# A change to a kernel

A Trainium2 kernel in raw Bass. Each change is traced through the code before it is run; then its result is given, and at the end why.

## The inputs

From the reference program:

~~~python
kernel_name = 'mk_flamingo_gated_d2_seqx_r4_20f384'
~~~

The reference program's inputs, by name, type and shape:

~~~text
x: float32 [16, 256, 256]
ctx_2048: float32 [16, 256, 512]
itok_Bx1_68_817: int32 [16, 1]
g_xattn: float32 [2]
g_ffn: float32 [2]
L0_xattn_b: float32 [256]
L0_ffn_W_qkv: float32 [256, 768]
L0_ffn_b_qkv: float32 [768]
L0_ffn_W_gate: float32 [256, 8]
L0_ffn_b_gate: float32 [8]
L0_ffn_W_experts: float32 [8, 256, 256]
L0_ffn_b_experts: float32 [8, 256]
L1_xattn_w_qkv: float32 [768, 256]
L1_xattn_w_proj: float32 [256, 256]
L1_xattn_b_proj: float32 [256]
L1_ffn_w_qkv: float32 [256, 768]
L1_ffn_w_o: float32 [256, 256]
L1_ffn_g1: float32 [256]
L1_ffn_b1: float32 [256]
L1_ffn_wg: float32 [256, 8]
L1_ffn_w1: float32 [8, 256, 1024]
L1_ffn_bb1: float32 [8, 1024]
L1_ffn_w2: float32 [8, 1024, 256]
L1_ffn_bb2: float32 [8, 256]
L1_ffn_g2: float32 [256]
L1_ffn_b2: float32 [256]
~~~

## The kernel

This version passes the check below. Parts that the changes do not touch are left out, as marked.

~~~python
from contextlib import ExitStack
import concourse.bass as bass
from concourse import mybir
F32 = mybir.dt.float32
BF16 = mybir.dt.bfloat16
I32 = mybir.dt.int32
U32 = mybir.dt.uint32
ALU = mybir.AluOpType
ACT = mybir.ActivationFunctionType
AX = mybir.AxisListType
P = 128
B, T, D = 16, 256, 256
H, HD, E = 16, 16, 8
F = 1024
NT = T // P
DC = D // P
FC = F // P
TILES = B * NT
TOPK = 2
SLOT_TILES = TILES * TOPK + E - 1
COLS = SLOT_TILES + 2
ROWS_OUT = B * T * TOPK
PAIRS, QT = B // 2, 2 * NT
LANES = 2
TURNS = B // LANES
G = 2
HG = H // G
QH = 4
VW = 32
SCALE = HD ** -0.5
EPS = 1e-5
MASKED = -1e12
FUTURE = -3e38
PRODUCTS = 6 * HD
BIAS = PRODUCTS + 3
ROWS = BIAS + 3
SINGLES = ((0, 1), (1, 2), (0, 2))
STACK_DMAS = 1 + len(SINGLES)
EXPS = 10
UNITS = ("l0 cross", "l0 self", "l1 joint", "l1 causal")
STAGE_US = {"LOAD": 3, "LN": 6, "XT": 2, "KT": 1, "Q": 2, "K": 2, "SPLIT": 4, "STACKW": 3, "V": 2, "STACKR": 5, "UNBIAS": 0, "GATE": 1, "GEXP": 0,
            "S": 0.8, "M": 1, "MT": 3, "T": 0.8, "PV": 1.5, "OT": 3, "OTT": 3, "PROJ": 3, "STORE": 3}
NEWTON = 3
SUBSTEPS = {"LN": 3 + NEWTON, "TOP": 6}
def attention_steps(l, u, start, fill):
    srcs = 2 if u == 2 else 1
    out, rows_at = [], []
    now = start
    for g in range(G):
        for h in range(g * HG, (g + 1) * HG):
            for s in range(srcs):
                out.append((now, ("S", l, u, (h, s))))
                now += STAGE_US["S"]
        out += [(now, ("M", l, u, g)), (now + STAGE_US["M"], ("MT", l, u, g))]
        rows_at.append(now + STAGE_US["M"] + STAGE_US["MT"])
    now = start
    for g in range(G):
        now = max(now, rows_at[g])
        for h in range(g * HG, (g + 1) * HG):
            for s in range(srcs):
                out.append((now, ("T", l, u, (h, s))))
                now += STAGE_US["T"]
            if h % QH == QH - 1:
                out += [(now + 1.5 * STAGE_US["T"], ("PV", l, u, h // QH)),
                        (now + 1.5 * STAGE_US["T"] + STAGE_US["PV"], ("OT", l, u, h // QH))]
    end = now + 1.5 * STAGE_US["T"] + STAGE_US["PV"] + STAGE_US["OT"]
    out += [(start + (end - start) * (k + 0.5) / len(fill), s) for k, s in enumerate(fill)]
    return sorted(out, key=lambda x: x[0]), end
def lane_steps(l):
    out, now = [], 0
    def follow(*names, u):
        nonlocal now
        for n in names:
            for k in range(SUBSTEPS.get(n, 1)):
                out.append((now, (n, l, u, k)))
                now += STAGE_US[n] / SUBSTEPS.get(n, 1)
    for u in range(4):
        if u == 0:
            follow("LOAD", "KT", "LN", "XT", "SPLIT", "STACKW", "STACKR", u=u)
        else:
            follow("LN", "XT", "K", "Q", "SPLIT", "V", "STACKW", u=u)
            if u == 1:
                follow("GATE", "GEXP", u=u)
            follow("STACKR", u=u)
        fill = []
        if u == 1:
            fill = [("UNBIAS", l, u, 0)] + [("TOP", l, u, k) for k in range(SUBSTEPS["TOP"])] + [("CT", l, u, 0), ("MBIAS", l, u, 0)]
            fill += [("EXPERT", l, u, (t, e)) for t in range(NT) for e in range(0, E, 2)]
        steps, now = attention_steps(l, u, now, fill)
        out += steps
        if u >= 2:
            follow("OTT", "PROJ", u=u)
    follow("STORE", u=3)
    return out
LAG_US = 10
AHEAD = ("LOAD", "LN", "XT", "KT", "SPLIT", "STACKW", "STACKR")
def is_ahead(step):
    return step[0] in AHEAD and step[1:3] == (0, 0)
def merged_steps():
    at = []
    for l in range(LANES):
        steps = lane_steps(l)
        end = steps[-1][0] + STAGE_US["STORE"]
        first = min(t for t, s in steps if not is_ahead(s))
        for k, (t, s) in enumerate(steps):
            if l == 0:
                t += end if is_ahead(s) else 0
                t -= first
            at.append((t + l * LAG_US, l, k, s))
    return [s for *_, s in sorted(at)]
def turn_of(step, turn):
    return turn + 1 if is_ahead(step) else turn
STEPS = merged_steps()
HEAD = [s for s in STEPS if is_ahead(s)]
PRE = ("XT", "KT", "Q", "K", "V", "GATE", "CT", "MBIAS", "EXPERT", "OTT", "PROJ")
def numbered(keys):
    return {k: n for n, k in enumerate(keys)}
S_AT = numbered(s for s in STEPS if s[0] == "S")
T_AT = numbered(s for s in STEPS if s[0] == "T")
EX_AT = {}
for _l in range(LANES):
    EX_AT.update(numbered(s for s in STEPS if s[0] == "T" and s[1] == _l))
M_AT = numbered(s for s in STEPS if s[0] == "M")
PV_AT = numbered(s for s in STEPS if s[0] == "PV")
TR_AT = numbered(s for s in STEPS if s[0] in ("MT", "OT"))
PRE_AT = {}
for _l in range(LANES):
    PRE_AT.update(numbered(s for _, s in lane_steps(_l) if s[0] in PRE))
N_S, N_T, N_M, N_PV, N_TR = len(S_AT), len(T_AT), len(M_AT), len(PV_AT), len(TR_AT)
N_PRE = len(PRE_AT) // LANES
class Steps:
    def __init__(self, eng, sem, turn=0, per_turn=0, passed=None, before=0):
        self.eng, self.sem, self.base, self.n, self.passed = eng, sem, turn * per_turn + before, 0, passed
    def done(self, ins):
        ins.then_inc(self.sem, 1)
        self.n += 1
    def wait(self):
        self.eng.wait_ge(self.sem, self.base + self.n)
    def wait_alone(self):
        self.wait()
        self.stand()
    def stand(self):
        self.eng.sem_inc(self.passed, 1)
RSQRT_GUESS = 0x5F3759DF
DVE_STEPS, DVE_HEAD = 296, 19
POOL_STEPS, POOL_HEAD = 28, 4
ROUTE_STEPS, COMBINE_STEPS = 50, 60
def root_guess(dve, s, var, out, v):
    s.done(dve.tensor_scalar(v, var, EPS, None, ALU.add))
    s.wait()
    s.done(dve.tensor_scalar(out.bitcast(I32), v.bitcast(I32), 1, None, ALU.logical_shift_right))
    s.wait()
    s.done(dve.tensor_scalar(out.bitcast(I32), out.bitcast(I32), -1.0, float(RSQRT_GUESS), ALU.mult, ALU.add))
def root_step(dve, s, out, v, w):
    s.done(dve.tensor_tensor(w, out, out, ALU.mult))
    s.wait()
    s.done(dve.scalar_tensor_tensor(out=w, in0=w, scalar=-0.5, in1=v, op0=ALU.mult, op1=ALU.mult))
    s.wait()
    s.done(dve.scalar_tensor_tensor(out=out, in0=w, scalar=1.5, in1=out, op0=ALU.add, op1=ALU.mult))
def inverse_root(dve, s, var, out, v, w):
    root_guess(dve, s, var, out, v)
    s.wait()
    for _ in range(NEWTON):
        root_step(dve, s, out, v, w)
        s.wait()
def norm_moments(dve, s, src, stats, mv, rstd, root_v, root_w, n):
    for t in range(n):
        s.done(dve.bn_stats(stats[:, t, :], src[:, t, :]))
    s.wait_alone()
    for t in range(n):
        s.done(dve.bn_aggr(mv[:, t, :], stats[:, t, :]))
    s.wait()
    inverse_root(dve, s, mv[:, :, 1], rstd[:, :], root_v[:, :], root_w[:, :])
def layer_norm(dve, s, src, dst, stats, mv, rstd, root_v, root_w, n):
    norm_moments(dve, s, src, stats, mv, rstd, root_v, root_w, n)
    for t in range(n):
        s.done(dve.tensor_scalar(dst[:, t, :], src[:, t, :], mv[:, t, 0:1], rstd[:, t:t + 1], ALU.subtract, ALU.mult))
    s.wait()
def build(nc, x, ctx_in, itok, g_xattn, g_ffn, key_b, w0_qkv, b0_qkv, w0_gate, b0_gate, w0_exp, b0_exp,
          w1x_qkv, w1x_proj, b1x_proj, w1_qkv, w1_o, ln1_g, ln1_b, w1_gate, w_up, b_up, w_down, b_down,
          ln2_g, ln2_b, out):
    dram = lambda name, shape, dt: nc.dram_tensor(name, shape, dt, kind="Internal").ap()
# ... lines 183 to 190 left out
    with keep:
        tanh_g = keep.enter_context(nc.sbuf_tensor("tanh_g", [P, 4], F32))
        ident = keep.enter_context(nc.sbuf_tensor("ident", [P, P], F32))
        attention_phase(nc, locals())
        expert_phase(nc, locals())
def attention_phase(nc, a):
# ... lines 197 to 199 left out
    with own:
        sb = lambda name, shape, dt=F32: own.enter_context(nc.sbuf_tensor(name, shape, dt))
        sem = lambda name: own.enter_context(nc.semaphore(name))
        lanes = range(LANES)
        lsb = lambda name, shape, dt=F32: [sb(f"{name}{l}", shape, dt) for l in lanes]
        lsem = lambda name: [sem(f"{name}{l}") for l in lanes]
# ... lines 206 to 213 left out
        first = sb("first", [P, NT, E])
# ... lines 215 to 222 left out
        mt = [[sb(f"mt{l}{g}", [3 * HG, T], BF16) for g in range(G)] for l in lanes]
        ex = lsb("ex", [P, EXPS, 2 * T])
        ot = [sb(f"ot{k}", [P, T]) for k in range(2)]
# ... lines 226 to 235 left out
        ps = lambda name: own.enter_context(nc.psum_tensor(name, [P, 512], F32))
# ... lines 237 to 242 left out
        w_loaded, small_loaded, raw_loaded, itok_loaded = sem("w_loaded"), sem("small_loaded"), sem("raw_loaded"), sem("itok_loaded")
        consts_ready, setup_step, bias_ready, bias_stored = sem("consts_ready"), sem("setup_step"), sem("bias_ready"), sem("bias_stored")
        raw_turned, raw_copied, tanh_ready, pool_setup = sem("raw_turned"), sem("raw_copied"), sem("tanh_ready"), sem("pool_setup")
        x_loaded, xn_ready, vc_ready, unbiased = lsem("x_loaded"), lsem("xn_ready"), lsem("vc_ready"), lsem("unbiased")
        pre_ready, pre_read = lsem("pre_ready"), lsem("pre_read")
        q_split, k_split, q_stored, k_stored = lsem("q_split"), lsem("k_split"), lsem("q_stored"), lsem("k_stored")
        q_rows, k_rows, max_rows = lsem("q_rows"), lsem("k_rows"), lsem("max_rows")
        s_ready, s_read, t_ready, t_read = sem("s_ready"), sem("s_read"), sem("t_ready"), sem("t_read")
        m_ready, tr_ready, tr_read, pv_ready, pv_read = sem("m_ready"), sem("tr_ready"), sem("tr_read"), sem("pv_ready"), sem("pv_read")
        lg_ready, lg_exp, top_done, h_ready, stored = lsem("lg_ready"), lsem("lg_exp"), lsem("top_done"), lsem("h_ready"), lsem("stored")
        dve_step, pool_done, dve_passed, pool_passed = sem("dve_step"), sem("pool_done"), sem("dve_passed"), sem("pool_passed")
        W_DMAS, SMALL_DMAS, RAW_DMAS, STORES = 5, 8, 2, 2
        raw = ex[0][:, :, :].rearrange("p a b -> p (a b)")[:, 0:8 * D].rearrange("p (r n) -> p r n", n=D)
# ... lines 256 to 347 left out
            def _(act):
                act.wait_ge(small_loaded, 16 * SMALL_DMAS)
                act.activation(tanh_g[:, :], tanh_g[:, :], ACT.Tanh).then_inc(tanh_ready, 1)
                act.sem_inc(t_read, 2)
                act.sem_inc(pv_read, 1)
            @block.tensor
            def _(pe):
                pe.wait_ge(raw_loaded, 16 * RAW_DMAS)
                pe.wait_ge(pool_setup, 4)
                for k in range(8):
                    if k >= 2:
                        pe.wait_ge(raw_copied, k - 1)
                    for c in range(DC):
                        last = pe.transpose(s_ps[k % 2][:, c * P:(c + 1) * P], raw[:, k, c * P:(c + 1) * P], ident[:, :])
                    last.then_inc(raw_turned, 1)
        def o_done(l, u):
            return TR_AT[("OT", l, u, H // QH - 1)] + 2
        def pre_done(step):
            return PRE_AT[step] + 2
        with nc.Block() as block:
            @block.sync
            def _(sp):
                def stages(steps, turn):
                    def wait_all(*pairs):
                        values = [v if isinstance(v, int) else sp.snap(v) for _, v in pairs]
                        for (s, _), v in zip(pairs, values):
                            sp.wait_ge(s, v)
                    for step in steps:
                        it = turn_of(step, turn)
                        name, l, u, k = step
                        if name == "LOAD":
# ... lines 379 to 382 left out
                            for part in range(3):
                                row = one(bias_d)[:, part, :].unsqueeze(1).broadcast_to([1, H, T])
                                sp.dma_start(kc[l][PRODUCTS + part:PRODUCTS + part + 1, :, :], row).then_inc(x_loaded[l], 16)
                        if name == "STACKW":
                            for parts, ready, value, dst, done in ((pk[l], k_split[l], it * 4 + u + 1, k_d[l], k_stored[l]),
                                                                   (pq[l], q_split[l], it * 4 + u + 1, q_d[l], q_stored[l])):
                                wait_all((ready, value))
                                sp.dma_start(dst.rearrange("(c h) d a t -> (h d) c (a t)", c=DC),
                                             parts[:, :, :, :].rearrange("p c a t -> p c (a t)")).then_inc(done, 16)
                        if name == "STACKR":
                            kst = kc if u == 0 else ks
                            for operand, src, stored_, dst, done in ((0, q_d[l], q_stored[l], qs[l], q_rows[l]),
# ... lines 395 to 397 left out
                                for r, parts in enumerate(SINGLES):
                                    sp.dma_start(dst[(3 + r) * HD:(4 + r) * HD, :, :],
                                                 src[:, :, parts[operand], :].rearrange("h d t -> d h t")).then_inc(done, 16)
                        if name == "MT":
                            r = TR_AT[(name, l, u, k)]
                            wait_all((tr_read, it * N_TR + r + 2))
                            for part in range(3):
                                sp.dma_start(qs[l][BIAS + part:BIAS + part + 1, k * HG:(k + 1) * HG, :],
                                             mt[l][k][part * HG:(part + 1) * HG, :]).then_inc(max_rows[l], 16)
                        if name == "STORE":
                            one = lambda d: d[bass.ds(it + l * TURNS, 1)].rearrange("o p t n -> p (o t) n")
                            wait_all((pre_read[l], it * N_PRE + pre_done(("PROJ", l, 3, 0))))
                            sp.dma_start(one(a["x3_d"]), xs[l][:, :, :]).then_inc(stored[l], 16)
                            sp.dma_start(one(a["h_d"]), o[l][:, :, :]).then_inc(stored[l], 16)
                stages(HEAD, -1)
# ... lines 413 to 416 left out
                sp.wait_ge(x_loaded[0], 80 * (TURNS + 1))
                sp.wait_ge(q_rows[0], (TURNS * 4 + 1) * 16 * STACK_DMAS)
                sp.wait_ge(k_rows[0], (TURNS * 4 + 1) * 16 * STACK_DMAS)
            @block.tensor
            def _(pe):
                nc.disable_value_cache = True
                def stages(steps, turn):
                    def begin_pre(step):
                        pe.wait_ge(pre_read[step[1]], it * N_PRE + PRE_AT[step] + 1)
                    def turn_tokens(dst, src):
                        for c in range(DC):
                            for t in range(NT):
                                last = pe.transpose(dst[:, c * T + t * P:c * T + (t + 1) * P], src[:, t, c * P:(c + 1) * P], ident[:, :])
                        return last
                    def project_t(dst, w, at, src):
                        for half in range(DC):
                            for c in range(DC):
                                last = pe.matmul(dst[:, half * T:(half + 1) * T], w[:, c, at + half * P:at + (half + 1) * P],
                                                 src[:, c, :], start=c == 0, stop=c == DC - 1)
                        return last
                    def project(dst, w, src, n):
                        for t in range(NT):
                            for c in range(DC):
                                last = pe.matmul(dst[:, t * n:(t + 1) * n], src[:, c, t * P:(t + 1) * P], w[:, c, :],
                                                 start=c == 0, stop=c == DC - 1)
                        return last
                    for step in steps:
# ... lines 444 to 447 left out
                        if name == "XT":
                            pe.wait_ge(xn_ready[l], it * 4 + u + 1)
                            begin_pre(step)
                            turn_tokens(bank, xn[l]).then_inc(pre_ready[l], 1)
                        elif name == "KT":
                            pe.wait_ge(x_loaded[l], it * 80 + 80)
                            begin_pre(step)
                            turn_tokens(bank, ctx[l]).then_inc(pre_ready[l], 1)
                        elif name in ("Q", "K"):
                            begin_pre(step)
                            project_t(bank, w_of, 0 if name == "Q" else D, xt[l]).then_inc(pre_ready[l], 1)
                        elif name == "V":
                            begin_pre(step)
                            project(bank, w_of[:, :, 2 * D:3 * D], xt[l], D).then_inc(pre_ready[l], 1)
                        elif name == "GATE":
                            begin_pre(step)
                            project(bank, wg0, xt[l], E).then_inc(pre_ready[l], 1)
                        elif name == "CT":
                            pe.wait_ge(top_done[l], it + 1)
# ... lines 467 to 482 left out
                        elif name == "OTT":
                            pe.wait_ge(tr_read, it * N_TR + o_done(l, u))
                            begin_pre(step)
                            turn_tokens(bank, o[l]).then_inc(pre_ready[l], 1)
                        elif name == "PROJ":
                            begin_pre(step)
                            project(bank, wproj if u == 2 else wo, xt[l], D).then_inc(pre_ready[l], 1)
                        elif name == "S":
                            n = S_AT[step]
                            h, src = k
                            if h == 0 and src == 0:
                                pe.wait_ge(q_rows[l], (it * 4 + u + 1) * 16 * STACK_DMAS)
                                pe.wait_ge(k_rows[l], (it * 4 + u + 1) * 16 * STACK_DMAS)
                            pe.wait_ge(s_read, it * N_S + n + 1)
                            dst = s_ps[n % 2]
# ... lines 498 to 517 left out
                                                    mp[l][k][:, t, :, :].rearrange("p a b -> p (a b)"), ident_b[:, :])
                            last.then_inc(tr_ready, 1)
                        elif name == "T":
                            n = T_AT[step]
                            h, src = k
                            if h % HG == 0 and src == 0:
                                pe.wait_ge(max_rows[l], it * 4 * G * 48 + (u * G + h // HG + 1) * 48)
                                if u == 2 and h == 0:
                                    pe.wait_ge(unbiased[l], it + 1)
                            pe.wait_ge(t_read, it * N_T + n + 1)
                            dst = t_ps[n % 2]
                            kst = kc[l] if u == 0 or (u == 2 and src == 0) else ks[l]
                            if u == 3:
# ... lines 531 to 539 left out
                        elif name == "PV":
                            v = PV_AT[step]
                            srcs = 2 if u == 2 else 1
                            slots = {(j, s): ("T", l, u, (k * QH + j, s)) for j in range(QH) for s in range(srcs)}
                            pe.wait_ge(t_read, it * N_T + max(T_AT[s] for s in slots.values()) + 3)
                            if k == 0:
                                if u in (0, 2):
# ... lines 547 to 571 left out
            def _(act):
                def stages(steps, turn):
                    def produced(step):
                        act.wait_ge(pre_ready[step[1]], it * N_PRE + PRE_AT[step] + 1)
                    for step in steps:
                        it = turn_of(step, turn)
# ... lines 578 to 606 left out
                        elif name == "CT":
                            produced(step)
                            act.activation(combt[l][:, :], bank[0:E, 0:T], ACT.Copy).then_inc(pre_read[l], 1)
                        elif name == "GEXP":
                            act.wait_ge(lg_ready[l], it + 1)
                            act.activation(flat(pr[l]), flat(lg[l]), ACT.Exp).then_inc(lg_exp[l], 1)
                        elif name == "MT":
                            act.wait_ge(tr_ready, it * N_TR + TR_AT[step] + 1)
                            act.activation(mt[l][k][:, :], tr_b[0:3 * HG, 0:T], ACT.Copy).then_inc(tr_read, 1)
                        elif name == "T":
                            n = T_AT[step]
                            act.wait_ge(t_ready, it * N_T + n + 1)
                            w = 3 * P if u == 3 else 2 * T
                            act.activation(ex[l][:, EX_AT[step] % EXPS, 0:w], t_ps[n % 2][:, 0:w], ACT.Exp).then_inc(t_read, 1)
                        elif name == "PV":
                            v = PV_AT[step]
                            act.wait_ge(pv_ready, it * N_PV + v + 1)
                            act.activation(ot[v % 2][:, :], pv_ps[:, 0:T], ACT.Copy).then_inc(pv_read, 1)
                stages(HEAD, -1)
                with act.Fori(0, TURNS) as turn:
                    stages(STEPS, turn)
            @block.gpsimd
            def _(pool):
                def stages(steps, turn):
                    s = Steps(pool, pool_done, max(turn, 0) if isinstance(turn, int) else turn, POOL_STEPS, pool_passed, 1 if steps is HEAD else 1 + POOL_HEAD)
                    for step in steps:
                        it = turn_of(step, turn)
                        name, l, u, k = step
                        if name == "LOAD":
                            pool.wait_ge(x_loaded[l], it * 80 + 80)
                            s.wait_alone()
                            s.done(pool.tensor_copy(vc[l][:, :, :, 0:HD], ctx[l][:, :, D:2 * D].rearrange("p t (h d) -> p t h d", h=H)))
                            s.wait()
                            pool.sem_inc(vc_ready[l], 1)
                        elif name == "SPLIT":
                            s.wait()
                            pool.wait_ge(pre_read[l], it * N_PRE + pre_done(("KT" if u == 0 else "K", l, u, 0)))
                            s.done(pool.tensor_tensor(ak[l][:, :, :], ak[l][:, :, :], pk[l][:, :, 2, :], ALU.subtract))
                            s.wait_alone()
                            s.done(pool.tensor_copy(pk[l][:, :, 1, :], ak[l][:, :, :]))
                            s.wait()
# ... lines 648 to 661 left out
            def _(dve):
                def stages(steps, turn):
# ... lines 664 to 666 left out
                    def produced(step):
                        dve.wait_ge(pre_ready[step[1]], it * N_PRE + PRE_AT[step] + 1)
                    for step in steps:
                        it = turn_of(step, turn)
# ... lines 671 to 699 left out
                                for t in range(NT):
                                    last = dve.tensor_scalar(xn[l][:, t, :], xs[l][:, t, :], mv[l][:, t, 0:1], rstd[l][:, t:t + 1],
                                                             ALU.subtract, ALU.mult)
                                    if t < NT - 1:
                                        s.done(last)
                                last.then_inc(xn_ready[l], 1)
                        elif name == "SPLIT":
                            dve.wait_ge(pre_read[l], it * N_PRE + pre_done(("XT" if u == 0 else "Q", l, u, 0)))
                            s.done(dve.tensor_tensor(aq[l][:, :, :], aq[l][:, :, :], pq[l][:, :, 0, :], ALU.subtract))
                            s.wait()
                            s.done(dve.tensor_copy(pq[l][:, :, 1, :], aq[l][:, :, :]))
                            s.wait()
                            dve.tensor_tensor(pq[l][:, :, 2, :], aq[l][:, :, :], pq[l][:, :, 1, :], ALU.subtract).then_inc(q_split[l], 1)
# ... lines 713 to 717 left out
                        elif name == "S":
# ... lines 719 to 722 left out
                            parts = dst.shape[-1]
                            dve.tensor_reduce(dst, s_ps[n % 2][:, 0:w].rearrange("p (a b) -> p a b", a=parts), AX.X, ALU.max).then_inc(s_read, 1)
                        elif name == "M":
                            srcs = 2 if u == 2 else 1
                            hs = slice(k * HG, (k + 1) * HG)
                            dve.wait_ge(s_read, it * N_S + S_AT[("S", l, u, (k * HG + HG - 1, srcs - 1))] + 3)
                            if u == 3:
                                s.done(dve.tensor_copy(mx[l][:, hs, 0], mx3[l][:, hs, 0]))
# ... lines 731 to 739 left out
                            s.wait()
                            dve.tensor_tensor(part[2], mr[:, :, :], part[1], ALU.subtract).then_inc(m_ready, 1)
                        elif name == "OT":
                            dve.wait_ge(tr_ready, it * N_TR + TR_AT[step] + 1)
# ... lines 744 to 746 left out
                            dve.tensor_tensor(o[l][:, :, k * QH * HD:(k + 1) * QH * HD].rearrange("p t (j d) -> p t j d", j=QH), heads[:, :, :, 0:HD],
                                              rden[:, :, :].unsqueeze(3).broadcast_to([P, NT, QH, HD]), ALU.mult).then_inc(tr_read, 1)
                        elif name == "GATE":
                            produced(step)
# ... lines 751 to 789 left out
                        elif name == "MBIAS":
                            produced(step)
                            dve.tensor_copy(flat(moe[l]), bank[:, :]).then_inc(pre_read[l], 1)
                        elif name == "EXPERT":
                            t, e = k
# ... lines 795 to 819 left out
def expert_phase(nc, a):
    keep = ExitStack()
    with keep:
        sb = lambda name, shape, dt=F32: keep.enter_context(nc.sbuf_tensor(name, shape, dt))
        sem = lambda name: keep.enter_context(nc.semaphore(name))
# ... lines 825 to 835 left out
def pair(d, first):
    return d[bass.ds(first, 2)].rearrange("b p t n -> p b (t n)")
def flat_pair(z):
    return z[:, :, :].rearrange("p (b t) n -> p b (t n)", b=2)
def wait_alone(eng, sem, value, passed):
    eng.wait_ge(sem, value)
    eng.sem_inc(passed, 1)
def route(nc, a):
    own = ExitStack()
    with own:
        sb = lambda name, shape, dt=F32: own.enter_context(nc.sbuf_tensor(name, shape, dt))
        sem = lambda name: own.enter_context(nc.semaphore(name))
        ps = lambda name, w=512: own.enter_context(nc.psum_tensor(name, [P, w], F32))
# ... lines 849 to 858 left out
        first = sb("r_first", [P, E]); tile_i = sb("r_tile_i", [P, COLS], I32); tile_f = sb("r_tile_f", [P, COLS])
# ... lines 860 to 864 left out
        CHUNK = DC * QT
        PARTS = TILES // CHUNK
# ... lines 867 to 871 left out
        small, consts, step, passed, first_ready = sem("r_small"), sem("r_consts"), sem("r_step"), sem("r_passed"), sem("r_first_ready")
        loaded, h_ready, turned, ht_copied = ([sem(f"r_{n}{q}") for q in two] for n in ("loaded", "h_ready", "turned", "ht_copied"))
# ... lines 874 to 878 left out
            def _(sp):
                sp.dma_start(g1[:, :], a["ln1_g"].partition_broadcast(P)).then_inc(small, 16)
                sp.dma_start(b1[:, :], a["ln1_b"].partition_broadcast(P)).then_inc(small, 16)
                sp.dma_start(wg1[:, :, :], a["w1_gate"].rearrange("(c p) n -> p c n", p=P)).then_inc(small, 16)
                for q in two:
                    sp.sem_inc(h_stored[q], 16)
                    sp.sem_inc(turned[q], 1)
                    sp.sem_inc(ht_copied[q], 1)
                    sp.sem_inc(g_read[q], 1)
            @block.gpsimd
            def _(pool):
                pool.memset(ones[:, :], 1.0).then_inc(consts, 1)
                pool.memset(before[:, :], 1.0).then_inc(consts, 1)
                pool.iota(tile_i[:, :], pattern=[[1, COLS]], base=0, channel_multiplier=0).then_inc(consts, 1)
                pool.iota(lane_i[:, :], pattern=[[1, P]], base=0, channel_multiplier=0).then_inc(consts, 1)
                pool.iota(name_i[:, :].rearrange("p (b t) -> p b t", b=B), pattern=[[P * NT * TOPK, B], [TOPK, NT]], base=1,
                          channel_multiplier=NT * TOPK).then_inc(consts, 1)
                pool.wait_ge(consts, 5)
                pool.affine_select(out=before[:, :], in_=before[:, :], compare_op=ALU.is_ge, fill=0.0, base=-1,
                                   pattern=[[1, P]], channel_multiplier=-1).then_inc(consts, 1)
            @block.vector
            def _(dve):
                for k in range(E):
                    last = dve.memset(first[:, k:k + 1], float(E - k))
                last.then_inc(first_ready, 1)
                dve.wait_ge(first_ready, 1)
                dve.wait_ge(small, 48)
                dve.wait_ge(consts, 6)
# ... lines 907 to 989 left out
                def then(ins):
                    s.done(ins)
                    s.wait()
# ... lines 993 to 1070 left out
def run_experts(nc, a):
    own = ExitStack()
    with own:
        sb = lambda name, shape, dt=F32: own.enter_context(nc.sbuf_tensor(name, shape, dt))
        sem = lambda name: own.enter_context(nc.semaphore("x_" + name))
        ps = lambda name: own.enter_context(nc.psum_tensor(name, [P, 512], F32))
        ident, expert_of, row_of, dest_of, wup, wdn, bup, bdn = (a[n] for n in ("ident", "expert_of", "row_of", "dest_of", "wup", "wdn", "bup", "bdn"))
        HALF = F // 2
        rows = [sb(f"x_rows{k}", [P, D]) for k in range(2)]; rows_t = sb("x_rows_t", [P, DC, P])
# ... lines 1080 to 1085 left out
        turned, rows_ready, up_ready, pre_ready, act_turned, act_ready, y_ready, y_done = (
            sem(n) for n in ("turned", "rows_ready", "up_ready", "pre_ready", "act_turned", "act_ready", "y_ready", "y_done"))
        loaded, y_stored = ([sem(f"{n}{k}") for k in range(2)] for n in ("loaded", "y_stored"))
        y_free, pool_step, pool_passed = sem("y_free"), sem("pool_step"), sem("pool_passed")
        LAST = SLOT_TILES - 1
        with nc.Block() as block:
            @block.sync
            def _(sp):
                sp.sem_inc(turned, 2)
                sp.sem_inc(rows_ready, 1)
                sp.sem_inc(pre_ready, 2)
                sp.sem_inc(act_ready, 2)
                sp.sem_inc(y_done, 1)
                sp.sem_inc(y_free, 2)
                sp.wait_ge(a["w_loaded"], 16 * (3 * E + 2))
# ... lines 1101 to 1103 left out
                def column(z, n):
                    return z[:, n:n + 1] if isinstance(n, int) else z[:, bass.ds(n, 1)]
                def load(n, k, copies):
                    wait_alone(pool, turned, n + 1, pool_passed)
                    pool.tensor_copy(row_now[k][:, :], column(row_of, n)).then_inc(pool_step, 1)
                    wait_alone(pool, pool_step, copies + 1, pool_passed)
                    pool.indirect_dma_start(rows[k][:, :], None, a["hn_d"].rearrange("b p t n -> (b p t) n"),
                                            bass.IndirectOffsetOnAxis(ap=row_now[k][:, :].bitcast(U32), axis=0)).then_inc(loaded[k], 16)
                def store(n, k, use, copies):
                    wait_alone(pool, y_done, n + 2, pool_passed)
                    pool.tensor_copy(dest_now[k][:, :], column(dest_of, n)).then_inc(pool_step, 1)
                    wait_alone(pool, pool_step, copies + 1, pool_passed)
                    pool.indirect_dma_start(a["y_d"].rearrange("b p t n -> (b p t) n"), bass.IndirectOffsetOnAxis(ap=dest_now[k][:, :], axis=0),
                                            y[k][:, :], None, bounds_check=ROWS_OUT - 1, oob_is_err=False).then_inc(y_stored[k], 16)
                    pool.wait_ge(y_stored[k], use * 16 + 16)
                    pool.sem_inc(y_free, 1)
# ... lines 1120 to 1130 left out
                def expert(n):
                    at = slice(n, n + 1) if isinstance(n, int) else bass.ds(n, 1)
                    return pe.value_load(expert_of[0:1, at], min_val=0, max_val=E - 1)
                def turn(n, k, use):
                    pe.wait_ge(loaded[k], use * 16 + 16)
                    pe.wait_ge(rows_ready, n + 1)
                    for c in range(DC):
                        last = pe.transpose(rt_ps[:, c * P:(c + 1) * P], rows[k][:, c * P:(c + 1) * P], ident[:, :])
                    last.then_inc(turned, 1)
                def up(n, x):
                    pe.wait_ge(rows_ready, n + 2)
                    for h in range(2):
                        pe.wait_ge(pre_ready, n * 2 + h + 1)
                        for c in range(DC):
                            last = pe.matmul(up_ps[h][:, :], rows_t[:, c, :], wup[:, c, bass.ds(x, 1), h * HALF:(h + 1) * HALF].rearrange("p e f -> p (e f)"),
                                             start=c == 0, stop=c == DC - 1)
                        last.then_inc(up_ready, 1)
                def turn_hidden(n):
                    for h in range(2):
                        pe.wait_ge(pre_ready, n * 2 + h + 3)
                        pe.wait_ge(act_ready, n * 2 + h + 1)
                        for f in range(FC // 2):
                            last = pe.transpose(at_ps[h][:, f * P:(f + 1) * P], pre[h][:, f * P:(f + 1) * P], ident[:, :])
                        last.then_inc(act_turned, 1)
                def down(n, x):
                    pe.wait_ge(y_done, n + 1)
                    pe.wait_ge(act_ready, n * 2 + 4)
                    for f in range(FC):
                        h, g = divmod(f, FC // 2)
                        last = pe.matmul(y_ps[:, 0:D], act_t[h][:, g * P:(g + 1) * P], wdn[:, bass.ds(x, 1), f, :].rearrange("p e n -> p (e n)"),
                                         start=f == 0, stop=f == FC - 1)
                    last.then_inc(y_ready, 1)
# ... lines 1163 to 1177 left out
                def copy_rows(n):
                    act.wait_ge(turned, n + 3)
                    act.activation(rows_t[:, :, :].rearrange("p c t -> p (c t)"), rt_ps[:, 0:DC * P], ACT.Copy).then_inc(rows_ready, 1)
                def gelu(n):
                    for h in range(2):
                        act.wait_ge(act_turned, n * 2 + h + 1)
                        act.activation(act_t[h][:, :], at_ps[h][:, :], ACT.Gelu_apprx_tanh).then_inc(act_ready, 1)
# ... lines 1185 to 1194 left out
                def expert(n):
                    at = slice(n, n + 1) if isinstance(n, int) else bass.ds(n, 1)
                    return dve.value_load(expert_of[0:1, at], min_val=0, max_val=E - 1)
                def add_up(n, x):
                    for h in range(2):
                        dve.wait_ge(up_ready, n * 2 + h + 1)
                        dve.tensor_tensor(pre[h][:, :], up_ps[h][:, :], bup[:, bass.ds(x, 1), h * HALF:(h + 1) * HALF].rearrange("p e f -> p (e f)"),
                                          ALU.add).then_inc(pre_ready, 1)
                def add_down(n, k, x):
                    dve.wait_ge(y_free, n + 1)
                    dve.wait_ge(y_ready, n + 1)
                    dve.tensor_tensor(y[k][:, :], y_ps[:, 0:D], bdn[:, bass.ds(x, 1), :].rearrange("p e n -> p (e n)"), ALU.add).then_inc(y_done, 1)
# ... lines 1207 to 1214 left out
def combine(nc, a):
    own = ExitStack()
    with own:
        sb = lambda name, shape, dt=F32: own.enter_context(nc.sbuf_tensor(name, shape, dt))
        two = range(2)
        sems = lambda name: [own.enter_context(nc.semaphore(f"c_{name}{q}")) for q in two]
# ... lines 1221 to 1229 left out
        small, rows_ready, step, passed, sp_passed = (
            own.enter_context(nc.semaphore(f"c_{n}")) for n in ("small", "rows_ready", "step", "passed", "sp_passed"))
        with nc.Block() as block:
            @block.sync
            def _(sp):
                sp.dma_start(g2[:, :], a["ln2_g"].partition_broadcast(P)).then_inc(small, 16)
                sp.dma_start(b2[:, :], a["ln2_b"].partition_broadcast(P)).then_inc(small, 16)
                for q in two:
                    sp.sem_inc(out_stored[q], 32)
            @block.vector
            def _(dve):
                dve.wait_ge(small, 32)
                for z in (g2, b2):
                    dve.tensor_scalar(z[:, :], z[:, :], tanh_g[:, 3:4], None, ALU.mult).then_inc(rows_ready, 1)
                dve.wait_ge(rows_ready, 2)
# ... lines 1245 to 1263 left out
            def _(pool):
                with pool.Fori(0, PAIRS // 2) as it:
                    row = lambda z: z[:, :].unsqueeze(1).broadcast_to([P, QT, D])
                    for q in two:
                        pool.wait_ge(loaded[q], it * 48 + 48)
                        pool.tensor_tensor(xb[q][:, :, :], xb[q][:, :, :], row(b2), ALU.add).then_inc(x_ready[q], 1)
                        pool.wait_ge(x_ready[q], it + 1)
                        pool.sem_inc(passed, 1)
            @block.scalar
            def _(act):
                with act.Fori(0, PAIRS // 2) as it:
                    for q in two:
                        act.wait_ge(moments[q], it + 1)
                        for t in range(QT):
                            last = act.activation(hb[q][:, t, :], hb[q][:, t, :], ACT.Identity, bias=shift[q][:, t:t + 1], scale=rstd[q][:, t:t + 1])
                        last.then_inc(normed[q], 1)
# ... lines 1280 to 1304 left out
_INS = ['x', 'ctx_2048', 'itok_Bx1_68_817', 'g_xattn', 'g_ffn', 'L0_xattn_b', 'L0_ffn_W_qkv', 'L0_ffn_b_qkv', 'L0_ffn_W_gate',
# ... lines 1306 to 1308 left out
def kernel(**inputs):
# ... lines 1310 to 1315 left out
    for name in _INS:
        arr = _np.ascontiguousarray(inputs[name])
        arrays[f"in_{name}"] = arr
        args.append(nc.dram_tensor(f"in_{name}", arr.shape, _mybir.dt.from_np(arr.dtype), kind="ExternalInput").ap())
    args.append(nc.dram_tensor("out_0", [B, T, D], F32, kind="ExternalOutput").ap())
# ... lines 1321 to 1324 left out
~~~

## The check

Each version is built for the chip and then run in the instruction-level simulator with its race detector on. The run must end, and the outputs must be finite and agree with the reference within bounds. A version can fail by a data race, a semaphore race, a deadlock, NaN or inf, wrong values, a read of memory that it has not written, or a refusal by the build. The simulator fills memory that was never written with NaN and refuses most reads of bytes that still belong to an earlier tile. The race detector takes semaphore waits and drains, with what follows from them, as order. Queue order serves between TensorE's matmuls and transposes, except in the row-tile case below; on another engine it does not order a compute instruction's write after an earlier compute instruction's read, whatever the distance. It also counts as data races, when nothing orders them, two engines on one PSUM bank and 32-partition quadrant, reads included; two matmuls from different row tiles of one tiling mode into one bank and quadrant; and two Pool instructions in which different Q7 cores both read or both write the same 16 partitions, the cores being counted from each operand's start partition. A wait on an engine's compute instruction covers its earlier compute instructions. Most reads of SBUF or PSUM bytes last written under another tensor's name are refused, padding included.

## Change 1, to the kernel above

~~~diff
--- before.py
+++ after.py
@@ -38,81 +38,145 @@
 STACK_DMAS = 1 + len(SINGLES)
 EXPS = 10
 UNITS = ("l0 cross", "l0 self", "l1 joint", "l1 causal")
-STAGE_US = {"LOAD": 3, "LN": 6, "XT": 2, "KT": 1, "Q": 2, "K": 2, "SPLIT": 4, "STACKW": 3, "V": 2, "STACKR": 5, "UNBIAS": 0, "GATE": 1, "GEXP": 0,
-            "S": 0.8, "M": 1, "MT": 3, "T": 0.8, "PV": 1.5, "OT": 3, "OTT": 3, "PROJ": 3, "STORE": 3}
+USES = {"LOAD": [("sp", 3.2), ("wire", 2.0)], "XT": [("pe", 0.7), ("act", 0.5)], "KT": [("pe", 0.7), ("act", 1.0)],
+        "K": [("pe", 2.2), ("act", 1.0)], "Q": [("pe", 1.8), ("act", 1.0)], "V": [("pe", 1.8), ("act", 0.5)],
+        "KSPLIT": [("pool", 4.3)], "QSPLIT": [("dve", 1.8)], "STACKW": [("sp", 0.9), ("wire", 2.2)], "STACKR": [("sp", 3.8), ("wire", 2.0)],
+        "UNBIAS": [("pool", 3.5)], "GATE": [("pe", 0.8), ("dve", 0.5)], "GEXP": [("act", 0.1)], "TOP": [("dve", 0.5)],
+        "CT": [("pe", 0.2), ("act", 0.3)], "MBIAS": [("pe", 0.9), ("dve", 0.6)], "EXPERT": [("pe", 1.8), ("dve", 0.9)],
+        "S": [("pe", 0.28), ("dve", 0.6)], "M": [("dve", 0.7)], "MT": [("pe", 0.15), ("act", 0.26), ("sp", 1.4), ("wire", 2.0)],
+        "T": [("pe", 0.28), ("act", 0.48)], "PV": [("pe", 1.1), ("act", 0.26)], "OT": [("pe", 0.25), ("dve", 0.44)],
+        "OTT": [("pe", 0.5), ("act", 0.5)], "PROJ": [("pe", 2.0), ("dve", 0.6)], "STORE": [("sp", 0.9), ("wire", 2.0)]}
+USES_OF_UNIT = {("XT", 0): [("pe", 0.7), ("act", 1.0)], ("K", 1): [("pe", 2.2), ("act", 1.4)], ("Q", 1): [("pe", 1.8), ("act", 1.4)],
+                ("V", 1): [("pe", 1.8), ("dve", 0.6)], ("S", 3): [("pe", 0.33), ("dve", 0.47)], ("T", 3): [("pe", 0.33), ("act", 0.37)],
+                ("M", 3): [("dve", 1.0)], ("PV", 2): [("pe", 2.1), ("act", 0.26)], ("PROJ", 2): [("pe", 2.0), ("dve", 1.4)]}
+LN_US = (1.0, 1.8, 2.6, 1.0)
+HOP_US = 0.17
+LATER_US = {"UNBIAS": -5.922, "TOP": -1.34, "QSPLIT": -0.871, "CT": -0.206, "V": 0.893, "M": -2.127, "MBIAS": -4.239, "STACKR": -7.64, "STORE": -4.569, "Q": -4.873, "STACKW": -10.252, "LN": -2.062, "KSPLIT": 0.235, "OTT": -0.084, "GATE": -7.676, "PROJ": 0.188, "EXPERT": 0.208, "K": 0.243, "MT": -0.226, "S": -0.029, "XT": -0.006, "OT": 0.008}
+LONG_WAY = 0.002
+LAG_US = 6.53
 NEWTON = 3
 SUBSTEPS = {"LN": 3 + NEWTON, "TOP": 6}
-def attention_steps(l, u, start, fill):
-    srcs = 2 if u == 2 else 1
-    out, rows_at = [], []
-    now = start
-    for g in range(G):
-        for h in range(g * HG, (g + 1) * HG):
-            for s in range(srcs):
-                out.append((now, ("S", l, u, (h, s))))
-                now += STAGE_US["S"]
-        out += [(now, ("M", l, u, g)), (now + STAGE_US["M"], ("MT", l, u, g))]
-        rows_at.append(now + STAGE_US["M"] + STAGE_US["MT"])
-    now = start
-    for g in range(G):
-        now = max(now, rows_at[g])
-        for h in range(g * HG, (g + 1) * HG):
-            for s in range(srcs):
-                out.append((now, ("T", l, u, (h, s))))
-                now += STAGE_US["T"]
-            if h % QH == QH - 1:
-                out += [(now + 1.5 * STAGE_US["T"], ("PV", l, u, h // QH)),
-                        (now + 1.5 * STAGE_US["T"] + STAGE_US["PV"], ("OT", l, u, h // QH))]
-    end = now + 1.5 * STAGE_US["T"] + STAGE_US["PV"] + STAGE_US["OT"]
-    out += [(start + (end - start) * (k + 0.5) / len(fill), s) for k, s in enumerate(fill)]
-    return sorted(out, key=lambda x: x[0]), end
-def lane_steps(l):
-    out, now = [], 0
-    def follow(*names, u):
-        nonlocal now
-        for n in names:
-            for k in range(SUBSTEPS.get(n, 1)):
-                out.append((now, (n, l, u, k)))
-                now += STAGE_US[n] / SUBSTEPS.get(n, 1)
-    for u in range(4):
-        if u == 0:
-            follow("LOAD", "KT", "LN", "XT", "SPLIT", "STACKW", "STACKR", u=u)
-        else:
-            follow("LN", "XT", "K", "Q", "SPLIT", "V", "STACKW", u=u)
-            if u == 1:
-                follow("GATE", "GEXP", u=u)
-            follow("STACKR", u=u)
-        fill = []
-        if u == 1:
-            fill = [("UNBIAS", l, u, 0)] + [("TOP", l, u, k) for k in range(SUBSTEPS["TOP"])] + [("CT", l, u, 0), ("MBIAS", l, u, 0)]
-            fill += [("EXPERT", l, u, (t, e)) for t in range(NT) for e in range(0, E, 2)]
-        steps, now = attention_steps(l, u, now, fill)
-        out += steps
-        if u >= 2:
-            follow("OTT", "PROJ", u=u)
-    follow("STORE", u=3)
-    return out
-LAG_US = 10
-AHEAD = ("LOAD", "LN", "XT", "KT", "SPLIT", "STACKW", "STACKR")
+AHEAD = ("LOAD", "LN", "XT", "KT", "KSPLIT", "QSPLIT", "STACKW", "STACKR")
+PRE = ("XT", "KT", "Q", "K", "V", "GATE", "CT", "MBIAS", "EXPERT", "OTT", "PROJ")
 def is_ahead(step):
     return step[0] in AHEAD and step[1:3] == (0, 0)
+def lane_threads(l):
+    operands, scores, maxima, exps, outputs, side, needs = [], [], [], [], [], [], {}
+    def add(to, name, u, k, *on):
+        step = (name, l, u, k)
+        to.append(step)
+        needs[step] = [x for x in on if x]
+        return step
+    done = None
+    for u in range(4):
+        srcs = 2 if u == 2 else 1
+        ready = add(operands, "LOAD", u, 0) if u == 0 else done
+        keys = add(operands, "KT", u, 0, ready) if u == 0 else None
+        if u == 0:
+            key_parts = add(operands, "KSPLIT", u, 0, keys)
+        for k in range(SUBSTEPS["LN"]):
+            ready = add(operands, "LN", u, k, ready, expert if u == 2 else None)
+        turned = queries = add(operands, "XT", u, 0, ready)
+        values = keys
+        if u:
+            keys = add(operands, "K", u, 0, turned)
+            key_parts = add(operands, "KSPLIT", u, 0, keys)
+            queries = add(operands, "Q", u, 0, turned)
+        query_parts = add(operands, "QSPLIT", u, 0, queries)
+        written = add(operands, "STACKW", u, 0, key_parts, query_parts)
+        if u:
+            values = add(side, "V", u, 0, turned)
+        if u == 1:
+            chain = add(side, "GEXP", u, 0, add(side, "GATE", u, 0, turned))
+            add(side, "UNBIAS", u, 0, done)
+            for k in range(SUBSTEPS["TOP"]):
+                chain = add(side, "TOP", u, k, chain)
+            chain = add(side, "MBIAS", u, 0, add(side, "CT", u, 0, chain))
+            for t in range(NT):
+                for e in range(0, E, 2):
+                    expert = add(side, "EXPERT", u, (t, e), chain)
+        rows = add(operands, "STACKR", u, 0, written)
+        slots = [(h, s) for h in range(H) for s in range(srcs)]
+        for g in range(G):
+            mine = [add(scores, "S", u, x, rows) for x in slots if x[0] // HG == g]
+            split = add(maxima, "MT", u, g, add(maxima, "M", u, g, *mine))
+            for q in range(g * HG // QH, (g + 1) * HG // QH):
+                parts = [add(exps, "T", u, x, split) for x in slots if x[0] // QH == q]
+                done = add(outputs, "OT", u, q, add(outputs, "PV", u, q, values, *parts))
+        if u >= 2:
+            done = add(outputs, "PROJ", u, 0, add(outputs, "OTT", u, 0, done))
+    add(outputs, "STORE", 3, 0, done)
+    return [outputs, exps, maxima, scores, operands, side], needs
 def merged_steps():
-    at = []
+    threads, needs = [], {}
     for l in range(LANES):
-        steps = lane_steps(l)
-        end = steps[-1][0] + STAGE_US["STORE"]
-        first = min(t for t, s in steps if not is_ahead(s))
-        for k, (t, s) in enumerate(steps):
-            if l == 0:
-                t += end if is_ahead(s) else 0
-                t -= first
-            at.append((t + l * LAG_US, l, k, s))
-    return [s for *_, s in sorted(at)]
+        mine, on = lane_threads(l)
+        needs.update(on)
+        if l == 0:
+            ahead = [s for s in needs if is_ahead(s)]
+            for s in needs:
+                needs[s] = [x for x in needs[s] if is_ahead(s) or not is_ahead(x)]
+            needs[ahead[0]] = [("STORE", 0, 3, 0)]
+            mine = [[s for s in thread if not is_ahead(s)] for thread in mine] + [ahead]
+        threads += mine
+    order, end, free, banks, tail = [], {}, {}, {}, {}
+    users = {}
+    for step, on in needs.items():
+        for x in on:
+            users.setdefault(x, []).append(step)
+    def tail_of(step):
+        if step not in tail:
+            tail[step] = sum(us + HOP_US for _, us in uses_of(step)) + max([tail_of(x) for x in users.get(step, [])], default=0)
+        return tail[step]
+    while any(threads):
+        best = None
+        for thread in threads:
+            if not thread or any(x not in end for x in needs[thread[0]]):
+                continue
+            step = thread[0]
+            name, l, u, k = step
+            bank = name if name in "ST" else "tr" if name in ("MT", "OT") else "pv" if name == "PV" else l if name in PRE else None
+            slots = 2 if name in ("S", "T") else 1
+            used = banks.get(bank, [])
+            if name == "T" and len(banks.get(("ex", l), [])) >= EXPS and banks[("ex", l)][-EXPS] not in end:
+                continue
+            if name == "PV" and len(banks.get("ot", [])) >= 2 and banks["ot"][-2] not in end:
+                continue
+            start = max([l * LAG_US] + [end[x] + HOP_US for x in needs[step]])
+            if bank is not None and len(used) >= slots:
+                start = max(start, used[-slots] + HOP_US)
+            start = max(start, free.get(uses_of(step)[0][0], 0))
+            score = start + LATER_US.get(name, 0) - LONG_WAY * tail_of(step)
+            if best is None or score < best[0]:
+                best = (score, start, thread, bank)
+        _, now, thread, bank = best
+        step = thread.pop(0)
+        name, l, u, k = step
+        for engine, us in uses_of(step):
+            if engine != "wire":
+                now = max(now, free.get(engine, 0))
+            now += us
+            if engine != "wire":
+                free[engine] = now
+            now += HOP_US
+        end[step] = now - HOP_US
+        if bank is not None:
+            banks.setdefault(bank, []).append(end[step])
+        if name == "T":
+            banks.setdefault(("ex", l), []).append(("PV", l, u, k[0] // QH))
+        if name == "PV":
+            banks.setdefault("ot", []).append(("OT", l, u, k))
+        order.append(step)
+    return order
+def uses_of(step):
+    name, l, u, k = step
+    if name == "LN":
+        return [("dve", LN_US[u] if k == 0 else 0.65 if k == SUBSTEPS["LN"] - 1 else 0.47)]
+    return USES_OF_UNIT.get((name, u), USES.get(name))
 def turn_of(step, turn):
     return turn + 1 if is_ahead(step) else turn
 STEPS = merged_steps()
 HEAD = [s for s in STEPS if is_ahead(s)]
-PRE = ("XT", "KT", "Q", "K", "V", "GATE", "CT", "MBIAS", "EXPERT", "OTT", "PROJ")
 def numbered(keys):
     return {k: n for n, k in enumerate(keys)}
 S_AT = numbered(s for s in STEPS if s[0] == "S")
@@ -125,7 +189,7 @@
 TR_AT = numbered(s for s in STEPS if s[0] in ("MT", "OT"))
 PRE_AT = {}
 for _l in range(LANES):
-    PRE_AT.update(numbered(s for _, s in lane_steps(_l) if s[0] in PRE))
+    PRE_AT.update(numbered(s for s in sorted(STEPS, key=lambda s: not is_ahead(s)) if s[0] in PRE and s[1] == _l))
 N_S, N_T, N_M, N_PV, N_TR = len(S_AT), len(T_AT), len(M_AT), len(PV_AT), len(TR_AT)
 N_PRE = len(PRE_AT) // LANES
 class Steps:
@@ -246,7 +310,8 @@
         x_loaded, xn_ready, vc_ready, unbiased = lsem("x_loaded"), lsem("xn_ready"), lsem("vc_ready"), lsem("unbiased")
         pre_ready, pre_read = lsem("pre_ready"), lsem("pre_read")
         q_split, k_split, q_stored, k_stored = lsem("q_split"), lsem("k_split"), lsem("q_stored"), lsem("k_stored")
-        q_rows, k_rows, max_rows = lsem("q_rows"), lsem("k_rows"), lsem("max_rows")
+        q_rows, k_rows = lsem("q_rows"), lsem("k_rows")
+        max_rows = [[sem(f"max_rows{l}{g}") for g in range(G)] for l in lanes]
         s_ready, s_read, t_ready, t_read = sem("s_ready"), sem("s_read"), sem("t_ready"), sem("t_read")
         m_ready, tr_ready, tr_read, pv_ready, pv_read = sem("m_ready"), sem("tr_ready"), sem("tr_read"), sem("pv_ready"), sem("pv_read")
         lg_ready, lg_exp, top_done, h_ready, stored = lsem("lg_ready"), lsem("lg_exp"), lsem("top_done"), lsem("h_ready"), lsem("stored")
@@ -403,7 +468,7 @@
                             wait_all((tr_read, it * N_TR + r + 2))
                             for part in range(3):
                                 sp.dma_start(qs[l][BIAS + part:BIAS + part + 1, k * HG:(k + 1) * HG, :],
-                                             mt[l][k][part * HG:(part + 1) * HG, :]).then_inc(max_rows[l], 16)
+                                             mt[l][k][part * HG:(part + 1) * HG, :]).then_inc(max_rows[l][k], 16)
                         if name == "STORE":
                             one = lambda d: d[bass.ds(it + l * TURNS, 1)].rearrange("o p t n -> p (o t) n")
                             wait_all((pre_read[l], it * N_PRE + pre_done(("PROJ", l, 3, 0))))
@@ -521,7 +586,7 @@
                             n = T_AT[step]
                             h, src = k
                             if h % HG == 0 and src == 0:
-                                pe.wait_ge(max_rows[l], it * 4 * G * 48 + (u * G + h // HG + 1) * 48)
+                                pe.wait_ge(max_rows[l][h // HG], (it * 4 + u + 1) * 48)
                                 if u == 2 and h == 0:
                                     pe.wait_ge(unbiased[l], it + 1)
                             pe.wait_ge(t_read, it * N_T + n + 1)
@@ -638,7 +703,7 @@
                             s.done(pool.tensor_copy(vc[l][:, :, :, 0:HD], ctx[l][:, :, D:2 * D].rearrange("p t (h d) -> p t h d", h=H)))
                             s.wait()
                             pool.sem_inc(vc_ready[l], 1)
-                        elif name == "SPLIT":
+                        elif name == "KSPLIT":
                             s.wait()
                             pool.wait_ge(pre_read[l], it * N_PRE + pre_done(("KT" if u == 0 else "K", l, u, 0)))
                             s.done(pool.tensor_tensor(ak[l][:, :, :], ak[l][:, :, :], pk[l][:, :, 2, :], ALU.subtract))
@@ -703,7 +768,7 @@
                                     if t < NT - 1:
                                         s.done(last)
                                 last.then_inc(xn_ready[l], 1)
-                        elif name == "SPLIT":
+                        elif name == "QSPLIT":
                             dve.wait_ge(pre_read[l], it * N_PRE + pre_done(("XT" if u == 0 else "Q", l, u, 0)))
                             s.done(dve.tensor_tensor(aq[l][:, :, :], aq[l][:, :, :], pq[l][:, :, 0, :], ALU.subtract))
                             s.wait()
~~~

### Trace

1. The hunks, in order.
   - Hunk 1 replaces `STAGE_US`, `attention_steps`, `lane_steps` and the time-sorted `merged_steps` with `lane_threads` and a greedy list scheduler. It splits SPLIT into KSPLIT and QSPLIT and sets `LAG_US = 6.53`. Apart from that split it changes only the order in `STEPS`, and so can change numbers in `S_AT`, `T_AT`, `M_AT`, `PV_AT` and `TR_AT`.
   - Hunk 2 derives `PRE_AT` from `STEPS`, ahead steps first.
   - Hunks 3, 4 and 5 turn `max_rows[l]` into `max_rows[l][g]`, at its declaration, in the SP increments and in the PE wait.
   - Hunks 6 and 7 rename the Pool branch to KSPLIT and the DVE branch to QSPLIT.

2. Does the Python of the scheduler run to its end? `uses_of` is defined before `STEPS = merged_steps()`. `expert if u == 2 else None` reads `expert` only after unit 1 has set it. Each step name has a `USES` entry, and LN is handled apart. For lane 0 the ahead steps form one thread, LOAD, KT, KSPLIT, LN x6, XT, QSPLIT, STACKW, STACKR, with LOAD needing `("STORE", 0, 3, 0)`. Non-ahead needs on ahead steps are dropped, so `tail_of` has no cycle.

3. Can every thread be blocked, leaving `best` as None? T is held while the PV of the tenth T back is missing. In unit 2 a PV takes 4*2 = 8 T, so T number 10 of that unit (from 0) needs the PV of its T 0, whose eight parts are already placed. PV is held while the OT two PVs back is missing. Each lane's outputs alternate PV and OT, so at most one PV per lane is open and its OT needs only that PV. No stall arises.

4. Do the per-engine totals still hold? Units and step kinds per lane are the same as before. The old SPLIT ran a Pool part and a DVE part, and each half is now one named step on the same engine. Pool's HEAD is LOAD plus KSPLIT, DVE's is LN plus QSPLIT, so `POOL_HEAD`, `DVE_HEAD` and the two per-turn totals see the same instructions. `Steps.n` counts at emission, so a new order does not break a wait.

5. `PRE_AT` and the semaphores `pre_ready`, `pre_read`. For lane 0, KT and XT are emitted one turn early. They get numbers 0 and 1 and use `it = turn + 1`. In `STEPS` they follow STORE, which follows PROJ 3. Are all other lane 0 PRE steps before them? V 3 precedes PV 3 and EXPERT precedes LN 2, so yes. After turn 0 the counter has run through its N_PRE, and KT waits `pre_read >= 1*N_PRE + 0 + 1`, the initial 1 included as `pre_done`'s `+ 2` shows. For lane 1 the sort key is the same for every step, so the order is emission order. This closes.

6. `max_rows`. SP adds three DMAs of 16, that is 48, to `max_rows[l][k]` per unit. PE waits `(it * 4 + u + 1) * 48`. First trip: it 0, u 0 gives 48. Middle: it 3, u 2 gives 720 = 15 units of 48. Last: it 7, u 3 gives 1536 = 32*48. Could DMAs of the next unit fill this count? MT of unit u+1 needs M, S and the operands built from `done` of unit u, whose last PV follows the T steps that made the wait. With one semaphore per group, group 1's increments can no longer meet group 0's wait either. That agrees with the Trainium skill on DMA, which asks for one semaphore per in-flight slot. Two more semaphores are taken, of the 256 on the core, of which some are reserved. No printed line still uses the old form; lines 395 to 397 and 413 to 416 are left out.

7. `ex` slots. ACT writes `ex[l][:, EX_AT[step] % EXPS, 0:w]` after `t_ready`; PE reads the slot in PV. A lane has 16+16+32+16 = 80 T, a multiple of 10, so the slots continue over the turn. The scheduler places T number n after the PV of T n-10. PE issues that PV before the T, so ACT's wait on `t_ready` covers the earlier PE reads. The last ten slots of a turn are read by PVs in that same turn. This closes.

8. `ot[v % 2]` and the PSUM banks. `N_PV` is 32, even. The check on `banks["ot"][-2]` puts OT of v-2 ahead of PV v on PE, and ACT waits `pv_ready`. `N_S` is 160 and `N_T` is 160, both even, so `n % 2` agrees over the turn edge. MT and OT share the tr counter in `TR_AT` order; SP's `r + 2` matches an initial 1. The counter rule does not depend on which order is chosen.

9. Deadlock. Every engine walks the same list, so a wait is safe where its producer stands earlier. QSPLIT waits for XT or Q, KSPLIT for KT or K, and STACKW for both splits; `needs` has these. PV in unit 0 reads the Pool copy `vc`, made in LOAD. PV in later units has V in `needs`. T has MT of its group, CT the last TOP, LN 2 the last EXPERT, and STORE the PROJ. T in unit 2 waits `unbiased[l]`; UNBIAS is ahead of EXPERT on the side thread, hence ahead of LN 2. The printed waits close.

10. Buffers reused between units. `xt[l]` is read by K, Q, V, GATE, EXPERT and PROJ. XT 2 follows LN 2, which follows EXPERT; OTT follows the PVs and hence V. For XT 1 and XT 3 the previous unit's `done` comes after its V. `mt[l][k]` is rewritten by ACT only after T has waited `max_rows[l][k]`, which covers the DMA reads. `qs` bias rows go by group, and the S steps of the other group read other heads. These close.

11. Neighbours on one engine. Queue order on DVE does not place a write after an earlier read. For `rden` the next OT waits `tr_ready`, whose PE transposes follow `tr_read` of the earlier OT, so that is ordered. For `mr`, the last tensor_tensor of M reads it and increments only `m_ready`. Could another M follow and write it at once? M waits `s_read` of its own last S on DVE. M has a bias of -2.127, so it is usually picked right after that S, and then the wait covers the earlier M. The first instructions of M are partly left out (731 to 739).

12. UNBIAS on Pool. It may now stand earlier relative to KSPLIT of unit 1. Its `needs` hold `done` of unit 0, so the T reads of `kc` precede it in the list. The wait in the code itself is left out (648 to 661). Whether LN scratch is per lane is also left out (671 to 699), and LN substeps of both lanes may now interleave.

13. Weighing. No printed line gives a fault. The counters are order-free, the slot rules for `ex` and `ot` are enforced by the scheduler, and the one reordering that would have endangered `max_rows` is met by a semaphore per group. The riskiest new access is ACT's write of an `ex` slot under the greedy order, closed by `banks[("ex", l)][-EXPS] not in end`. What remains is a possible data race on DVE or Pool scratch in unprinted lines. The forecast is a pass.

Verdict before the run: it passes the check (chance of passing: 77 in 100).

### Result

The version passed the check.

## Why change 1 passed

A near version failed with a semaphore race:

~~~text
SemaphoreRace: PE (I-13305) waits for semaphore $136 max_rows0 >= 336, which can be met by SP (I-454) (incremented it to 304), SP (I-455) (incremented it to 320), SP (I-456) (incremented it to 336) and also by SP (I-460) (incremented it to 352), SP (I-461) (incremented it to 368), SP (I-462) (incremented it to 384): on hardware the wait may pass after either.
~~~

From that version to this one:

~~~diff
--- before.py
+++ after.py
@@ -311,5 +311,6 @@
         pre_ready, pre_read = lsem("pre_ready"), lsem("pre_read")
         q_split, k_split, q_stored, k_stored = lsem("q_split"), lsem("k_split"), lsem("q_stored"), lsem("k_stored")
-        q_rows, k_rows, max_rows = lsem("q_rows"), lsem("k_rows"), lsem("max_rows")
+        q_rows, k_rows = lsem("q_rows"), lsem("k_rows")
+        max_rows = [[sem(f"max_rows{l}{g}") for g in range(G)] for l in lanes]
         s_ready, s_read, t_ready, t_read = sem("s_ready"), sem("s_read"), sem("t_ready"), sem("t_read")
         m_ready, tr_ready, tr_read, pv_ready, pv_read = sem("m_ready"), sem("tr_ready"), sem("tr_read"), sem("pv_ready"), sem("pv_read")
@@ -468,5 +469,5 @@
                             for part in range(3):
                                 sp.dma_start(qs[l][BIAS + part:BIAS + part + 1, k * HG:(k + 1) * HG, :],
-                                             mt[l][k][part * HG:(part + 1) * HG, :]).then_inc(max_rows[l], 16)
+                                             mt[l][k][part * HG:(part + 1) * HG, :]).then_inc(max_rows[l][k], 16)
                         if name == "STORE":
                             one = lambda d: d[bass.ds(it + l * TURNS, 1)].rearrange("o p t n -> p (o t) n")
@@ -586,5 +587,5 @@
                             h, src = k
                             if h % HG == 0 and src == 0:
-                                pe.wait_ge(max_rows[l], it * 4 * G * 48 + (u * G + h // HG + 1) * 48)
+                                pe.wait_ge(max_rows[l][h // HG], (it * 4 + u + 1) * 48)
                                 if u == 2 and h == 0:
                                     pe.wait_ge(unbiased[l], it + 1)
~~~

The likeliest break is `max_rows`. SP raises it for group 0 and group 1 of a unit, and PE waits for group 0 at its first T. In the old order `STAGE_US` places that T at 10.4 us after the start of attention and group 1's MT at 13.8 (16.8 and 26.6 in unit 2). PE thus made group 1's transposes after the wait, and group 1's DMAs could not come early.

In `lane_threads`, MT of group 1 needs only M of group 1, not the T steps of group 0, so the scheduler may put it first. The near version keeps one semaphore per lane. Its wait, 336 = (3*2 + 0 + 1)*48, is turn 0, unit 3, group 0. The message says that 304 to 336 and also 352 to 384 can meet it; the second three are, by count, group 1's DMAs.

`.then_inc(max_rows[l][k], 16)` with `pe.wait_ge(max_rows[l][h // HG], (it * 4 + u + 1) * 48)` removes this. The next increment of a group's semaphore belongs to the next unit, whose scores need `done` of this one, hence PVs after that T. The deciding rule is behind the message: an increment that a wait does not count, but that could meet it in place of one that it counts, must be ordered after the wait or after the increments that it counts. The DMA page supports it with one semaphore per in-flight slot.

On a chip. No chip run of this version is shown, and a pass in the simulator leaves that open.

The trace in hindsight. The forecast was right. Step 6 decided it: it counts 48 per unit and group, shows that the next unit cannot add early, and says that group 1 can no longer meet group 0's wait. It does not show from the two schedulers why the old shared count was safe and the new order makes it unsafe.

Step 10 is false in "For XT 1 and XT 3 the previous unit's `done` comes after its V": unit 0 has no V, since V is added only under `if u:`, and its `values` is KT. XT 3 stands.

Steps 11 and 12 rested on left-out lines, and step 11 also on a guess from the M bias. The pass settles those doubts about DVE scratch and UNBIAS for the simulator only.

To carry over. When a change reorders the steps of a static schedule, check for each semaphore shared by several DMA groups whether the next group's increments still depend on the wait for the previous group or on the increments which that wait counts.
